# Start-up rework: the constant-table load, the first weight cast, the normalisation scales on Pool, and one later weight cast moved between queues, engines and slots

A Trainium2 kernel in raw Bass, reviewed for correctness before it was run.

## The reference

~~~python
import numpy as np
import jax
import jax.numpy as jnp
def _softmax(x, axis=-1):
    return jax.nn.softmax(x, axis=axis)
def _gelu(x):
    return jax.nn.gelu(x, approximate=True)
def _silu(x):
    return jax.nn.silu(x)
def _sigmoid(x):
    return jax.nn.sigmoid(x)
def _layernorm(x, axis=-1, eps=1e-05):
    m = jnp.mean(x, axis=axis, keepdims=True)
    v = jnp.var(x, axis=axis, keepdims=True)
    return (x - m) / jnp.sqrt(v + eps)
def _scatter_add(tgt, idx, src, axis=0):
    return tgt.at[idx].add(src)
def _segment_sum(src, seg, n):
    return jax.ops.segment_sum(src, seg, n)
kernel_name = 'mk_macaron_d1_jaxref_r4_378d84'
def setup_inputs(seed: int=0):
    np.random.seed(seed)
    _w = jnp.asarray
    def _L0_attn_setup():
        import jax, jax.numpy as jnp
        import numpy as np
        import math
        B, L, D, N2 = (8, 1024, 256, 32)
        def s4d_kernel(log_dt, log_A_real, A_imag, C_real, C_imag, length):
            dt = jnp.exp(log_dt)[:, None]
            A = -jnp.exp(log_A_real) + 1j * A_imag
            dtA = A * dt
            C = (C_real + 1j * C_imag) * (jnp.exp(dtA) - 1.0) / A
            t = jnp.arange(length, dtype=jnp.float32)
            vand = jnp.exp(dtA[:, :, None] * t)
            K = 2.0 * jnp.einsum('dn,dnl->dl', C, vand).real
            return K
        key = jax.random.key(seed)
        ks = jax.random.split(key, 6)
        x = jax.random.normal(ks[0], (B, L, D), dtype=jnp.float32)
        log_dt = jax.random.uniform(ks[1], (D,), minval=math.log(0.001), maxval=math.log(0.1)).astype(jnp.float32)
        log_A_real = jnp.log(0.5 * jnp.ones((D, N2), jnp.float32))
        A_imag = math.pi * jnp.broadcast_to(jnp.arange(N2, dtype=jnp.float32), (D, N2))
        C_real = jax.random.normal(ks[2], (D, N2), dtype=jnp.float32)
        C_imag = jax.random.normal(ks[3], (D, N2), dtype=jnp.float32)
        W = jax.random.normal(ks[4], (D, D), dtype=jnp.float32) / jnp.sqrt(jnp.float32(D))
        b = jax.random.normal(ks[5], (D,), dtype=jnp.float32) * 0.01
        return dict(x=x, log_dt=log_dt, log_A_real=log_A_real, A_imag=A_imag, C_real=C_real, C_imag=C_imag, W=W, b=b)
    _L0_attn_in = _L0_attn_setup()
    def _L0_ffn_setup():
        import jax, jax.numpy as jnp
        import numpy as np
        D_IN, D_HID = (256, 1024)
        def _ternary(key, shape):
            return jax.random.randint(key, shape, -1, 2).astype(jnp.float32)
        def _tlin(x, w, s):
            return jnp.einsum('bsi,oi->bso', x, w) * s
        key = jax.random.key(seed)
        ks = jax.random.split(key, 12)
        inv = lambda fan: 1.0 / np.sqrt(fan).astype(np.float32)
        return {'x': jax.random.normal(ks[0], (4, 512, D_IN), dtype=jnp.float32), 'w1_w': _ternary(ks[1], (D_HID, D_IN)), 'w1_s': jax.random.uniform(ks[2], (D_HID,), dtype=jnp.float32) * inv(D_IN), 'w2_w': _ternary(ks[3], (D_HID, D_IN)), 'w2_s': jax.random.uniform(ks[4], (D_HID,), dtype=jnp.float32) * inv(D_IN), 'h1_w': _ternary(ks[5], (D_HID, D_HID)), 'h1_s': jax.random.uniform(ks[6], (D_HID,), dtype=jnp.float32) * inv(D_HID), 'h2_w': _ternary(ks[7], (D_HID, D_HID)), 'h2_s': jax.random.uniform(ks[8], (D_HID,), dtype=jnp.float32) * inv(D_HID), 'w3_w': _ternary(ks[9], (D_IN, D_HID)), 'w3_s': jax.random.uniform(ks[10], (D_IN,), dtype=jnp.float32) * inv(D_HID)}
    _L0_ffn_in = _L0_ffn_setup()
    _d = {'L0_attn_x': _L0_attn_in['x'], 'L0_attn_log_dt': _L0_attn_in['log_dt'], 'L0_attn_log_A_real': _L0_attn_in['log_A_real'], 'L0_attn_A_imag': _L0_attn_in['A_imag'], 'L0_attn_C_real': _L0_attn_in['C_real'], 'L0_attn_C_imag': _L0_attn_in['C_imag'], 'L0_attn_W': _L0_attn_in['W'], 'L0_attn_b': _L0_attn_in['b'], 'L0_ffn_w1_w': _L0_ffn_in['w1_w'], 'L0_ffn_w1_s': _L0_ffn_in['w1_s'], 'L0_ffn_w2_w': _L0_ffn_in['w2_w'], 'L0_ffn_w2_s': _L0_ffn_in['w2_s'], 'L0_ffn_h1_w': _L0_ffn_in['h1_w'], 'L0_ffn_h1_s': _L0_ffn_in['h1_s'], 'L0_ffn_h2_w': _L0_ffn_in['h2_w'], 'L0_ffn_h2_s': _L0_ffn_in['h2_s'], 'L0_ffn_w3_w': _L0_ffn_in['w3_w'], 'L0_ffn_w3_s': _L0_ffn_in['w3_s']}
    _x0 = _d['L0_attn_x']
    _d['L0_attn_x'] = jax.random.normal(jax.random.fold_in(jax.random.key(seed), 1), (4, 1024, 256), dtype=_x0.dtype)
    del _x0
    return _d
def reference(L0_attn_x, L0_attn_log_dt, L0_attn_log_A_real, L0_attn_A_imag, L0_attn_C_real, L0_attn_C_imag, L0_attn_W, L0_attn_b, L0_ffn_w1_w, L0_ffn_w1_s, L0_ffn_w2_w, L0_ffn_w2_s, L0_ffn_h1_w, L0_ffn_h1_s, L0_ffn_h2_w, L0_ffn_h2_s, L0_ffn_w3_w, L0_ffn_w3_s):
    def _L0_attn_ref(x, log_dt, log_A_real, A_imag, C_real, C_imag, W, b):
        import jax, jax.numpy as jnp
        import numpy as np
        import math
        B, L, D, N2 = (8, 1024, 256, 32)
        def s4d_kernel(log_dt, log_A_real, A_imag, C_real, C_imag, length):
            dt = jnp.exp(log_dt)[:, None]
            A = -jnp.exp(log_A_real) + 1j * A_imag
            dtA = A * dt
            C = (C_real + 1j * C_imag) * (jnp.exp(dtA) - 1.0) / A
            t = jnp.arange(length, dtype=jnp.float32)
            vand = jnp.exp(dtA[:, :, None] * t)
            K = 2.0 * jnp.einsum('dn,dnl->dl', C, vand).real
            return K
        Bb, Ll, Dd = x.shape
        K = s4d_kernel(log_dt, log_A_real, A_imag, C_real, C_imag, Ll)
        n_fft = 2 * Ll
        x_t = jnp.transpose(x, (0, 2, 1))
        k_f = jnp.fft.rfft(K, n=n_fft)
        x_f = jnp.fft.rfft(x_t, n=n_fft)
        y = jnp.fft.irfft(x_f * k_f[None], n=n_fft)[:, :, :Ll]
        y = jnp.transpose(y, (0, 2, 1))
        y = jax.nn.gelu(y, approximate=False)
        return y @ W.T + b
    def _L0_ffn_ref(x, w1_w, w1_s, w2_w, w2_s, h1_w, h1_s, h2_w, h2_s, w3_w, w3_s):
        import jax, jax.numpy as jnp
        import numpy as np
        D_IN, D_HID = (256, 1024)
        def _ternary(key, shape):
            return jax.random.randint(key, shape, -1, 2).astype(jnp.float32)
        def _tlin(x, w, s):
            return jnp.einsum('bsi,oi->bso', x, w) * s
        h = jax.nn.silu(_tlin(x, w1_w, w1_s)) * _tlin(x, w2_w, w2_s)
        h = jax.nn.gelu(_tlin(h, h1_w, h1_s), approximate=False)
        h = jax.nn.gelu(_tlin(h, h2_w, h2_s), approximate=False)
        return _tlin(h, w3_w, w3_s)
    x = L0_attn_x
    x = x + 0.5 * _L0_ffn_ref(_layernorm(x, axis=-1), L0_ffn_w1_w, L0_ffn_w1_s, L0_ffn_w2_w, L0_ffn_w2_s, L0_ffn_h1_w, L0_ffn_h1_s, L0_ffn_h2_w, L0_ffn_h2_s, L0_ffn_w3_w, L0_ffn_w3_s)
    x = x + _L0_attn_ref(_layernorm(x, axis=-1), L0_attn_log_dt, L0_attn_log_A_real, L0_attn_A_imag, L0_attn_C_real, L0_attn_C_imag, L0_attn_W, L0_attn_b)
    x = x + 0.5 * _L0_ffn_ref(_layernorm(x, axis=-1), L0_ffn_w1_w, L0_ffn_w1_s, L0_ffn_w2_w, L0_ffn_w2_s, L0_ffn_h1_w, L0_ffn_h1_s, L0_ffn_h2_w, L0_ffn_h2_s, L0_ffn_w3_w, L0_ffn_w3_s)
    return x
_drawn_inputs = setup_inputs
def setup_inputs(seed=0):
    import zlib
    import numpy as np
    out = dict(_drawn_inputs(seed))
    spreads = {'L0_attn_log_A_real': (-0.6931471824645996, 0.2)}
    factors = {}
    for name, (base, spread) in spreads.items():
        noise = np.random.default_rng([zlib.crc32(name.encode()), seed]).standard_normal(out[name].shape)
        drawn = base * np.exp(spread * noise) if base else spread * noise
        out[name] = jnp.asarray(drawn.astype(out[name].dtype))
    for name, factor in factors.items():
        out[name] = (out[name] * factor).astype(out[name].dtype)
    return out
~~~

## The kernel before

This version passed the check below.

Parts that the change does not touch are left out, as marked.

~~~python
import math
from contextlib import ExitStack
import numpy as np
from concourse import mybir
P = 128
D = 256
HID = 1024
KH = HID // P
B = 4
L = 1024
NB = L // P
NT = B * NB
CH = 512
TPC = CH // P
NC = B * L // CH
PASSES = 2 * NC
NS = 32
DG = 64
F = 2 * P
EPS = 1e-5
F32 = mybir.dt.float32
F16 = mybir.dt.float16
I32 = mybir.dt.int32
ALU = mybir.AluOpType
ACT = mybir.ActivationFunctionType
AXX = mybir.AxisListType.X
E0, E1, E2 = 10, 7, 8
EQ = 12
EX, ED, EI, EY, EG, EW = 10, 12, 18, 0, 6, 10
EP, EK, EC = 12, 9, 12
POWERS = [P * j for j in range(1, NB)] + [1 << s for s in range(7)]
NP = len(POWERS)
# ... lines 33 to 36 left out
TWO_PI = 2.0 * math.pi
MAGIC = 12582912.0
PI_MAX = 3.1415925
# ... lines 40 to 43 left out
C_ID = 0
C_MASK = 128
C_NMASK = 129
C_HALF = 130
C_POW = 138
C_DA = 160
C_DB = 288
C_IR = 416
C_II = 544
C_WC = 672
C_WD = 928
C_END = 1184
def constants():
    c = np.zeros((P, C_END))
    c[:, C_ID:C_ID + P] = np.eye(P)
    t = np.arange(P)[:, None]
    f = np.arange(P)[None, :]
    cos = np.cos(2 * np.pi * ((f * t) % F) / F)
    sin = np.sin(2 * np.pi * ((f * t) % F) / F)
    alt = (-1.0) ** t[:, 0]
    c[:, C_DA:C_DA + P] = cos
    c[:, C_DB:C_DB + P] = -sin
    c[:, C_DB] = alt
    ft = np.arange(P)[:, None] * (P + np.arange(P)[None, :]) % F
    c[:, C_IR:C_IR + P] = 2.0 / F * np.cos(2 * np.pi * ft / F)
    c[0, C_IR:C_IR + P] = alt / F
    c[:, C_II:C_II + P] = -2.0 / F * np.sin(2 * np.pi * ft / F)
    c[0, C_II:C_II + P] = 1.0 / F
    for half in range(2):
        lt = np.arange(P)[:, None] + P * half
        co = np.cos(2 * np.pi * ((lt * f) % F) / F)
        si = -np.sin(2 * np.pi * ((lt * f) % F) / F)
# ... lines 76 to 80 left out
    c[1:, C_NMASK] = -1.0
    c[:, C_HALF:C_HALF + 2 * TPC] = -0.5
    c[:, C_POW:C_POW + NP] = POWERS
    return c.astype(np.float32)
def transforms16(c):
    out = []
    for lo, hi, e in ((C_DA, C_WC, np.repeat([ED, EI], 2 * P)), (C_WC, C_END, EC)):
        d = c[:, lo:hi].astype(np.float64) * 2.0 ** e
        high = d.astype(np.float16)
        out += [high, (d - high).astype(np.float16)]
    return np.concatenate(out, axis=1)
SLOTS = 26
H1, H2, REST = 0, 8, 16
MIXED = [("u", 0), ("u", 1), ("u", 2), ("u", 3), ("d", 0), ("u", 4), ("u", 5), ("d", 1), ("u", 6), ("u", 7)]
UPS = [REST + n for n, (what, _) in enumerate(MIXED) if what == "u"]
DOWNS = [REST + n for n, (what, _) in enumerate(MIXED) if what == "d"]
MIXED_GATES = [sum(what == "u" for what, _ in MIXED[:n + 1]) - 1 for n in range(len(MIXED))]
USES = [(what, m, l) for what, m in MIXED for l in range(2 if what == "u" else 1)]
EARLY = 3
WEIGHT_PIECES = 11
P_WH, P_W3 = 2, 10
STAGES = 4
POOL_CASTS = (1, 3, 5, 7, 9)
ACT_CASTS = (0, 2, 4, 6, 8, 10)
def T(i, s):
    return KH + SLOTS * i + s
CAST_AT = {2: 3, 4: 6, 6: 12, 8: 14, 10: 16}
SAME_AT = [T(13, s) for s in (9, 10, 14, 25)] + [T(14, s) for s in (2, 3, 10, 11, 12, 25)] + [T(15, 3)]
AGAIN = {13: ((0, 1), (2, 3, 4, 5)), 14: ((), (6, 7, 8, 9, 10))}
SIN_AT = 28
PROJECTION_AT = 17
FIRST = 5
def norm_slots(i):
    if i == 0:
        return 1, (8, 11), (9, 12)
    if i == FIRST - 1 or i > FIRST and (i - FIRST) % 2 == 0:
        return 5, (7, 11), (8, 12)
    return 2, (4, 7), (5, 8)
TAPS_HIGH_AT, TAPS_LOW_AT = T(3, 9), T(3, 11)
SPECTRUM_AT = T(3, 13), T(3, 15), T(3, 20), T(3, 23)
IMAGINARY_AT = T(3, 14), T(3, 16), T(3, 22), T(3, 25)
SPECTRUM_OUT_AT = T(3, 15), T(3, 20), T(4, 2), T(4, 3)
XN_AT, XHIGH_AT, XLOW_AT, XDFT_AT, XOUT_AT = (9, 10), 10, 11, (15, 15, 16, 18), (16, 17, 18, 20)
PRODUCTS_AT, SUM_AT, YHIGH_AT, YLOW_AT, INVERSE_AT = 25, 13, 14, 15, (19, 20)
GELU_AT, GLOW_AT = (20, 23), 25
PROJECT_AT, RESIDUAL_AT = (0, 1, 2, 3), (1, 2, 3, 4)
BIAS_AT = 14
SUMS_AT, SCALES_AT = (3, 4), 6
BESIDE = [0, 500, 2000, 2700, 2700, 2700, 2000, 6800] + [0, 500, 2000, 2700, 2700, 2700, 1500, 1000]
BESIDE += [200, 200, 200, 200, 1300, 200, 200, 1300, 200, 7300]
ROUNDS = (range(0, 2), range(2, 4))
RC = 16
FACTORS_HIGH_AT, FACTORS_LOW_AT = T(1, 25), T(2, 3)
SPREAD_AT = ((T(2, 8), T(2, 10), T(2, 20), T(3, 2)), (T(2, 10), T(2, 12), T(2, 23), T(3, 3)))
HALF_AT = ((T(2, 12), T(2, 14), T(3, 4), T(3, 6)), (T(2, 13), T(2, 15), T(3, 5), T(3, 7)))
MIX = ((0, 0), (0, 1), (1, 0))
N_FFN_SPLITS = PASSES * 3 * KH
N_SPLITS = N_FFN_SPLITS + 1 + 2 + 1 + 2 * B * 5
# ... lines 139 to 141 left out
class Strand:
    def __init__(self, steps):
        self.steps, self.at, self.owed, self.over = steps, 0, 0.0, False
    def run(self, slot, time=None):
        self.owed = 1.0 if time is None else min(self.owed + time, time)
        while not self.over and self.at <= slot and self.owed > 0:
            said = next(self.steps, None)
            if said is None:
                self.over = True
            elif isinstance(said, At):
                self.at = said.slot
            elif time is not None:
                self.owed -= said
class Waits:
# ... lines 156 to 161 left out
class Chain:
    def __init__(self, e, w, sem):
        self.e, self.w, self.sem, self.n = e, w, sem, 0
    def done(self, ins):
        ins.then_inc(self.sem, 1)
        self.n += 1
        return self.n
    def after(self, n=None):
        self.w.wait_ge(self.sem, self.n if n is None else n)
    def mul(self, o, a, b):
        self.after()
# ... lines 173 to 210 left out
def build_program(nc, x, w12, wh, w3, sc, s3, bias, wt, ks, cst, cst16, out):
    with ExitStack() as ctx:
        def sb(name, shape, dt=F32):
            return ctx.enter_context(nc.sbuf_tensor(name, shape, dt))
        def sem(name):
            return ctx.enter_context(nc.semaphore(name))
        wall = sb("wall", [P, 22528], F16)
        W12 = wall[:, 0:4096].rearrange("p (h l k n) -> p h l k n", h=2, l=2, k=2)
        WH = wall[:, 4096:20480].rearrange("p (l q k n) -> p l q k n", l=2, q=4, k=KH)
        W3 = wall[:, 20480:22528].rearrange("p (k n) -> p k n", k=KH)
        hab = sb("hab", [P, 2, KH, 2, CH], F16)
        h0 = sb("h0", [P, 2, 2, CH], F16)
        xr = sb("xr", [P, NT, D])
        xnp = sb("xnp", [P, TPC, D])
        sil = sb("sil", [P, 2, CH])
        ht = sb("ht", [P, 3, CH])
        g3 = sb("g3", [P, 3, NB, D])
        arena = sb("arena", [P, 10880])
        g16b = sb("g16b", [P, NB * P])
        cs = sb("cs", [P, C_END])
        wts = sb("wts", [P, 2, D])
        s3b = sb("s3b", [P, D])
        bb = sb("bb", [P, D])
        scr = sb("scr", [P, 4, KH])
        scf = sb("scf", [P, 4, KH])
        st6 = sb("st6", [P, 3, TPC, 6])
        mv = sb("mv", [P, 3, TPC, 2])
        rs = sb("rs", [P, 3, TPC])
        rn = sb("rn", [P, 3, TPC])
        bad = sb("bad", [P, 12])
        los = sb("los", [P, N_SPLITS])
        one = sb("one", [P, 1])
        one2 = sb("one2", [P, 1])
        one3 = sb("one3", [P, 1])
        tot = sb("tot", [P, 2])
        flag = sb("flag", [1, 1], I32)
        def pair16(flat):
            return flat.bitcast(F16).rearrange("p (h n) -> p h n", h=2)
        ident = cs[:, C_ID:C_ID + P]
        dft16 = cs[:, C_DA:C_WC].bitcast(F16).rearrange("p (h n) -> p h n", h=2)
        win16 = cs[:, C_WC:C_END].bitcast(F16).rearrange("p (h n) -> p h n", h=2)
        w16 = wts[:, :, :].rearrange("p k n -> p (k n)").bitcast(F16).rearrange("p (h k n) -> p h k n", h=2, k=2)
        stage = g3[:, :, :, :].rearrange("p c n d -> p (c n d)")
        pm = [[stage[:, 1024 * (2 * e + n):1024 * (2 * e + n + 1)].bitcast(F16).rearrange("p (o d g x) -> p o d g x", o=4, d=8, g=4)
               for n in range(2)] for e in range(2)]
        again = [arena[:, 2048 * i:2048 * (i + 1)] for i in range(2)]
        junk = arena[:, 4096:5120].bitcast(F16)
        xflat = xnp[:, 0:2, :].rearrange("p t d -> p (t d)")
        xpair = xnp[:, 2:4, :].rearrange("p t d -> p (t d)").bitcast(F16)
        kt = xr[:, 3 * NB:4 * NB, :]
        small = xr[:, 20:24, :].rearrange("p n d -> p (n d)")
        wt_raw = xr[:, 3 * TPC:3 * TPC + 2, :].rearrange("p k n -> p (k n)")
        ai, cr, ci = (small[:, 64 * i:64 * (i + 1)] for i in range(3))
# ... lines 264 to 266 left out
        s_ = [small[:, 448 + 64 * i:512 + 64 * i] for i in range(9)]
        mm = cs[:, C_POW:C_POW + NP].unsqueeze(2).to_broadcast([P, NP, DG])
        zs = [arena[:, 9088:9088 + W14], arena[:, 9984:9984 + W14]]
        pb = stage[:, 4096:6144].bitcast(F16).rearrange("p (o n) -> p o n", o=4)
        qf = [[arena[:, 4096 * e + 1024 * q:4096 * e + 1024 * (q + 1)].rearrange("p (d r) -> p d r", d=RC)
               for q in range(2)] for e in range(2)]
# ... lines 273 to 287 left out
        MAIN, WARM = 5, 14
        psf = [ctx.enter_context(nc.psum_tensor(f"psf{i}", [P, CH], F32)) for i in range(MAIN)]
        pss = [ctx.enter_context(nc.psum_tensor(f"pss{i}", [P, CH], F32)) for i in range(8 - MAIN)]
        xv = x.rearrange("b (n p) d -> p (b n) d", p=P)
        ov = out.rearrange("b (n p) d -> p (b n) d", p=P)
        pieces = [(w12[:, 2048 * i:2048 * (i + 1)], wall[:, 2048 * i:2048 * (i + 1)]) for i in range(2)]
        pieces += [(wh[:, 2048 * i:2048 * (i + 1)], wall[:, 4096 + 2048 * i:4096 + 2048 * (i + 1)]) for i in range(8)]
        pieces += [(w3, wall[:, 20480:22528])]
        def stage_of(i):
            k = i % STAGES
            return kt.rearrange("p j d -> p (j d)") if k == 3 else stage[:, 2048 * k:2048 * (k + 1)]
        s_x = [sem(f"s_x{i}") for i in range(NC)]
        s_x0a, s_cst, s_scl, s_ks, s_s3, s_bb, s_wt, s_dft = (sem(f"s_{n}") for n in (
            "x0a", "cst", "scl", "ks", "s3", "bb", "wt", "dft"))
        s_w0 = [sem(f"s_w0{i}") for i in range(2)]
        s_st = [sem(f"s_st{i}") for i in range(STAGES)]
        s_again = [sem(f"s_again{i}") for i in range(2)]
        s_out = [sem(f"s_out{i}") for i in range(NC)]
        s_cast, s_castp, s_cast2, s_same = sem("s_cast"), sem("s_castp"), sem("s_cast2"), sem("s_same")
        s_up, s_hid, s_down = sem("s_up"), sem("s_hid"), sem("s_down")
        s_silu, s_gate, s_gelu, s_hi, s_lo = (sem(f"s_{n}") for n in ("silu", "gate", "gelu", "hi", "lo"))
        s_y, s_xup, s_sc, s_init = sem("s_y"), sem("s_xup"), sem("s_sc"), sem("s_init")
        s_ln, s_lnc, s_rs, s_rsc = sem("s_ln"), sem("s_lnc"), sem("s_rs"), sem("s_rsc")
        s_nrm, s_phi, s_plo, s_t0 = sem("s_nrm"), sem("s_phi"), sem("s_plo"), sem("s_t0")
        s_tr = sem("s_tr")
        s_dve, s_pool = sem("s_dve"), sem("s_pool")
        s_ed, s_sin, s_half = sem("s_ed"), sem("s_sin"), sem("s_half")
        s_xn, s_xhi, s_yhi, s_ghi = sem("s_xn"), sem("s_xhi"), sem("s_yhi"), sem("s_ghi")
        s_pm, s_rnd, s_kt = ([sem(f"s_{n}{e}") for e in range(2)] for n in ("pm", "rnd", "kt"))
        s_spec, s_gd, s_xd, s_xf, s_inv, s_cg, s_proj = (sem(f"s_{n}") for n in (
            "spec", "gd", "xd", "xf", "inv", "cg", "proj"))
        s_c0, s_xb = sem("s_c0"), sem("s_xb")
        s_fl, s_flag = sem("s_fl"), sem("s_flag")
        s_turn, s_moved, s_chain = sem("s_turn"), sem("s_moved"), sem("s_chain")
        def tile(i, l, m):
            return 3 * KH * i + KH * l + m
        def bank_use(i, what, n=0):
            if what == "up":
                return 34 * i - 2 + USES.index(("u", n // 2, n % 2)) if i else n
            if what == "hid":
                return 16 + 34 * i + n
            return 34 * i + 32 + (USES.index(("d", n, 0)) if i + 1 < PASSES else n)
        def bank_free(n):
            if n < 16:
                return (s_gate if n % 2 else s_silu), n // 2 + 1
            i, s = divmod(n - 16, 34)
            if s < 16:
# ... lines 335 to 466 left out
        def dve_program(e):
# ... lines 468 to 518 left out
            def norm_first():
                w.wait_ge(s_rs, 2)
                for t in range(TPC):
                    e.tensor_scalar(xnp[:, t, :], rows_of(0)[:, t, :], mv[:, 0, t, 0:1], rs[:, 0, t:t + 1],
# ... lines 523 to 547 left out
            def taps():
                yield At(T(0, 14))
                w.wait_ge(s_cst, 16)
                w.wait_ge(s_ed, 1)
                yield from decays(ch)
# ... lines 553 to 581 left out
            def spectrum(q):
                msk, nms = cs[:, C_MASK:C_MASK + 1], cs[:, C_NMASK:C_NMASK + 1]
                go = [g3[:, i, 2 * q:2 * q + 2, :].rearrange("p j d -> p (j d)") for i in range(3)]
                bc, gd = pss[q % 2], gds[q % 2]
                w.wait_ge(s_spec, 2 * q + 2)
                w.wait_ge(s_gd, q + 1)
                ch.done(e.tensor_scalar(go[0], bc[:, :], msk, None, ALU.mult))
                ch.done(e.scalar_tensor_tensor(
                    out=go[1], in0=bc[:, :], scalar=nms, in1=gd, op0=ALU.mult, op1=ALU.add))
# ... lines 591 to 609 left out
            def products(u):
# ... lines 611 to 616 left out
                for c in (1, 2):
                    muls, total = {}, None
                    order = [("m", 0), ("m", 1)]
                    for j in range(2, NB):
                        order += [("m", j), ("a", j - 1)]
                    order.append(("a", NB - 1))
                    for kind, j in order:
                        ti = max(j - 1, 0) % 2
                        gj = g3[:, c, j, ds].unsqueeze(1).to_broadcast([P, NB - j, P])
                        tv = tmps[ti][:, 0:(NB - j) * P].rearrange("p (n d) -> p n d", n=NB - j) if j else None
                        if kind == "m" and j == 0:
                            total = ch.done(e.tensor_tensor(acc[:, c], xf[:, c], gj, ALU.mult))
# ... lines 629 to 679 left out
            def fixed(i, s):
# ... lines 681 to 683 left out
                if t == KH - 1:
                    w.wait_ge(s_s3, 16)
                    e.tensor_scalar(s3b[:, :], s3b[:, :], 0.5 * 2.0 ** -E2, None, ALU.mult).then_inc(s_sc, 1)
                if t == PROJECTION_AT + 2:
                    w.wait_ge(s_half, 1)
# ... lines 689 to 706 left out
                    if u % 2 and s == BIAS_AT:
                        time += bias_rows(u // 2)
                    for half in range(2):
                        if s == GLOW_AT:
                            time += gelu_low(u, half)
                if u % 2 == 0 and 0 <= u // 2 - 1 < B and s in RESIDUAL_AT:
                    time += residual(u // 2 - 1, RESIDUAL_AT.index(s))
                if 0 <= i < PASSES - 1:
                    at_sums, _, at_low = norm_slots(i)
                    if s == at_sums:
                        time += sums(i + 1)
                    for k in range(2):
                        if s == at_low[k]:
                            time += norm_low(i + 1, k)
                return time
            def slot(i, s):
                now["slot"] = T(i, s)
                quota = (0 if s < 0 or i < FIRST - 1 and s in UPS else BESIDE[s]) - fixed(i, s)
                strand.run(now["slot"], quota)
            e.memset(one[:, :], 1.0).then_inc(s_init, 1)
            e.memset(hab[:, 1, 0, 0, :], 0.0).then_inc(s_init, 1)
            sums(0)
            norm_first()
            w.wait_ge(s_w0[1], 16)
            e.tensor_scalar(wall[:, 1024:2048], stage[:, 1024:2048], 1.0, None, ALU.mult).then_inc(s_cast2, 1)
            for k in range(2):
                low_first(k)
            w.wait_ge(s_scl, 16)
            for n, e2 in enumerate((-E0, E1 - E0, -E1, -E2)):
                e.tensor_scalar(scf[:, n, :], scr[:, n, :], 2.0 ** e2, None, ALU.mult).then_inc(s_sc, 1)
            w.wait_ge(s_sc, 4)
            for m in range(KH):
                gate(0, m)
                if m:
                    split_low(tile(0, 0, m - 1))
                if m + 1 == KH:
                    split_low(tile(0, 0, m))
                slot(0, m - KH)
            for i in range(PASSES):
                for s in range(2 * KH):
                    split_low(tile(i, 1, s))
                    slot(i, s)
                if i + 1 < PASSES:
                    behind = tile(i + 1, 0, 0)
                    for n, (what, m) in enumerate(MIXED):
                        if what == "u":
                            gate(i + 1, m)
                        last = tile(i + 1, 0, MIXED_GATES[n]) - (what == "u" and m + 1 < KH)
# ... lines 755 to 760 left out
                else:
                    assert strand.over
                    w.wait_ge(s_lo, N_FFN_SPLITS)
                    ch.after()
                    e.tensor_tensor(los[:, :], los[:, :], los[:, :], ALU.mult).then_inc(s_fl, 1)
                    w.wait_ge(s_fl, 1)
                    e.tensor_scalar(los[:, :], los[:, :], 1e30, None, ALU.is_lt).then_inc(s_fl, 1)
                    w.wait_ge(s_fl, 2)
                    e.reduce_sum(tot[:, 0:1], los[:, :], AXX).then_inc(s_fl, 1)
                    e.reduce_sum(tot[:, 1:2], bad[:, 0:WEIGHT_PIECES], AXX).then_inc(s_fl, 1)
                    w.wait_ge(s_fl, 4)
                    e.tensor_tensor(tot[:, 0:1], tot[:, 0:1], tot[:, 1:2], ALU.subtract).then_inc(s_fl, 1)
                    for g in range(len(groups(i))):
                        down(i, g)
                        if g == 0:
                            w.wait_ge(s_fl, 6)
                            e.tensor_scalar(flag[:, :], pss[0][0:1, 0:1], float(P * N_SPLITS), None,
                                            ALU.not_equal).then_inc(s_flag, 1)
        def pool_program(e):
            w = Waits(e)
            ch = Chain(e, w, s_pool)
            now = {"slot": 0}
            def scales_of(i):
                r, n = rs[:, 0, :], 4 * i - 2
                w.wait_ge(s_ln, 8 * (i + 1))
                w.wait_ge(s_cst, 16)
                e.tensor_scalar(r, mv[:, 0, :, 1], EPS, 1.0, ALU.add, ALU.mult).then_inc(s_rs, 1)
                if i:
                    e.tensor_scalar(rn[:, 0, :], mv[:, 0, :, 0], -1.0, 0.0, ALU.mult, ALU.add).then_inc(s_rs, 1)
                w.wait_ge(s_rs, n + 2 if i else 1)
                e.tensor_tensor(r, r, cs[:, C_HALF:C_HALF + TPC], ALU.pow).then_inc(s_rs, 1)
                if i:
                    w.wait_ge(s_rs, n + 3)
                    e.tensor_tensor(rn[:, 0, :], rn[:, 0, :], r, ALU.mult).then_inc(s_rs, 1)
            def conv_scales(b):
                r, n = rs[:, 1:3, :], rn[:, 1:3, :]
                rf, nf = (t.rearrange("p s t -> p (s t)") for t in (r, n))
                w.wait_ge(s_lnc, 2 * NB * (b + 1))
                e.tensor_scalar(r, mv[:, 1:3, :, 1], EPS, 1.0, ALU.add, ALU.mult).then_inc(s_rsc, 1)
                e.tensor_scalar(n, mv[:, 1:3, :, 0], -1.0, 0.0, ALU.mult, ALU.add).then_inc(s_rsc, 1)
                w.wait_ge(s_rsc, 4 * b + 2)
                e.tensor_tensor(rf, rf, cs[:, C_HALF:C_HALF + NB], ALU.pow).then_inc(s_rsc, 1)
                w.wait_ge(s_rsc, 4 * b + 3)
                e.tensor_tensor(nf, nf, rf, ALU.mult).then_inc(s_rsc, 1)
            def cast(p):
                w.wait_ge(s_st[p % STAGES], st_count(p))
                e.tensor_copy(pieces[p][1], stage_of(p)).then_inc(s_castp, 1)
            def powers():
                yield At(mark["z"][0])
                w.wait_ge(s_cast, len(ACT_CASTS))
                w.wait_ge(s_cast2, 1)
                for o in range(4):
                    ch.done(e.memset(stage[:, 1024 * o:1024 * (o + 1)], 0.0))
                pmark["zero"] = now["slot"], ch.n
                yield 4000
                w.wait_ge(s_dve, mark["z"][1])
                for n, c in enumerate(ROUNDS[0]):
                    for time in doubled(ch, 0, c):
                        yield 2.2 * time
                    for time in halves(ch, 0, n):
                        pmark["qlo", n] = now["slot"], ch.n
                        yield 2.2 * time
# ... lines 823 to 832 left out
                ch.after()
                total = ch.done(e.tensor_tensor(
                    acc[:, 0], xf[:, 0], g3[:, 0, 0, ds].unsqueeze(1).to_broadcast([P, NB, P]), ALU.mult))
                yield 2600
                for j in range(1, NB):
                    tv = tmps[2][:, 0:(NB - j) * P].rearrange("p (n d) -> p n d", n=NB - j)
                    ch.after(total)
                    k = ch.done(e.tensor_tensor(
                        tv, xf[:, 0, 0:NB - j], g3[:, 0, j, ds].unsqueeze(1).to_broadcast([P, NB - j, P]), ALU.mult))
                    yield 300 + 2.3 * P * (NB - j)
                    ch.after(k)
                    add = e.tensor_tensor(acc[:, 0, j:NB], acc[:, 0, j:NB], tv, ALU.add)
                    if j + 1 == NB:
                        add.then_inc(s_c0, 1)
                    else:
                        total = ch.done(add)
                    yield 300 + 2.3 * P * (NB - j)
                pmark["products", u] = now["slot"], ch.n
            def beside():
                yield from powers()
                for u in range(2 * B):
                    yield from first_products(u)
            strand = Strand(beside())
            scales_of(0)
            cast(1)
            w.wait_ge(s_ks, 16)
            for n, _ in enumerate(rates(ch)):
                if n == 3:
                    cast(3)
            ch.after()
            e.memset(one3[:, :], 0.0).then_inc(s_ed, 1)
            for n, _ in enumerate(angles(ch)):
                if n == 1:
                    scales_of(1)
                if n < 3:
                    cast((5, 7, 9)[n])
            pmark["angles"] = 0, ch.n
            for i in range(PASSES):
                for s in range(SLOTS):
                    now["slot"] = T(i, s)
                    if 0 < i < PASSES - 1 and s == norm_slots(i)[0]:
                        scales_of(i + 1)
                    b = (i - FIRST + 1) // 2
                    if (i - FIRST) % 2 and s == SCALES_AT and 0 <= b < B:
                        conv_scales(b)
                    strand.run(now["slot"], 1700 if s in UPS else 3400)
            assert strand.over
        def act_program(e):
            w = Waits(e)
            def cast_first():
                w.wait_ge(s_w0[0], 16)
                e.activation(wall[:, 0:1024], stage[:, 0:1024], ACT.Copy).then_inc(s_cast, 1)
            def cast(p):
                w.wait_ge(s_st[p % STAGES], st_count(p))
# ... lines 887 to 911 left out
            def norm(i, k):
                w.wait_ge(s_rs, 4 * i + 2)
                w.wait_ge(s_t0, 2)
                w.wait_ge(s_plo, 2 * i + k)
# ... lines 916 to 998 left out
            def slot(i, s):
                t = T(i, s)
                for p, at in CAST_AT.items():
                    if t == at:
                        cast(p)
# ... lines 1004 to 1010 left out
                            norm(i + 1, k)
                for strand in strands:
                    strand.run(t)
                if t == TAPS_HIGH_AT:
                    taps_high()
                if t in IMAGINARY_AT:
                    spectrum(IMAGINARY_AT.index(t))
                u = i - FIRST
                if 0 <= u + 1 < 2 * B:
                    for part in range(2):
                        if s == XN_AT[part]:
                            x_normed(u + 1, part)
                    if s == XHIGH_AT:
                        x_high(u + 1)
                    for n in range(4):
                        if s == XOUT_AT[n]:
                            x_out(u + 1, n)
                if 0 <= u < 2 * B:
                    if s == YHIGH_AT:
                        y_high(u)
                    for half in range(2):
                        if s == GELU_AT[half]:
                            gelu_high(u, half)
            w.wait_ge(s_init, 2)
            e.activation(one2[:, :], hab[:, 1, 0, 0, 0:1], ACT.Silu)
            cast_first()
            for k in range(2):
                high_first(k)
            for m in range(KH):
                silu(0, m)
                if m:
                    split_high(tile(0, 0, m - 1))
                if m + 1 == KH:
                    split_high(tile(0, 0, m))
                slot(0, m - KH)
            for i in range(PASSES):
                for s in range(2 * KH):
                    gelu(i, s)
                    split_high(tile(i, 1, s))
                    slot(i, s)
                if i + 1 < PASSES:
                    behind = tile(i + 1, 0, 0)
                    for n, (what, m) in enumerate(MIXED):
                        if what == "u":
                            silu(i + 1, m)
                        last = tile(i + 1, 0, MIXED_GATES[n]) - (what == "u" and m + 1 < KH)
                        while behind <= last:
# ... lines 1058 to 1061 left out
        def pe_program(e):
            w = Waits(e)
            side_free = [None] * 3
            def main(n):
                if n >= MAIN:
# ... lines 1067 to 1073 left out
            def first_rows():
                w.wait_ge(s_cst, 16)
                banks = [side(k, s_plo, k + 1) for k in range(2)]
                for t in range(TPC):
# ... lines 1078 to 1082 left out
            def up(i, m):
                ms = slice(P * (m % 4), P * (m % 4 + 1))
                w.wait_ge(*cast_of(m // 4))
                for l in range(2):
                    bank = main(bank_use(i, "up", 2 * m + l))
                    if l:
                        w.wait_ge(s_cast2, 1)
                    for k in range(2):
                        for part in range(2):
# ... lines 1092 to 1226 left out
                if g == 0:
                    w.wait_ge(s_fl, 5)
                    e.matmul(side(0, s_flag, 1)[0:1, 0:1], tot[:, 0:1], one[:, :], start=True,
                             stop=True).then_inc(s_fl, 1)
            assert all(strand.over for strand in strands)
        def sp_program(e):
            w = Waits(e)
            def load_piece(p):
                if p >= STAGES:
                    w.wait_ge(*cast_of(p - STAGES))
                    if p == STAGES:
                        w.wait_ge(s_cast2, 1)
                e.dma_start(stage_of(p), pieces[p][0]).then_inc(s_st[p % STAGES], 16)
            def load_x(c):
                e.dma_start(xr[:, TPC * c:TPC * (c + 1), :], xv[:, TPC * c:TPC * (c + 1), :]).then_inc(s_x[c], 16)
            def turn(i):
                for k in range(2):
                    w.wait_ge(s_plo, 2 * i + k + 1)
                    w.wait_ge(s_up, 2 * KH * i)
                    e.dma_start_transpose(h0[:, k, :, :].rearrange("p h (t n) -> p (h t) n", t=TPC),
                                          xpair).then_inc(s_tr, 16)
            e.dma_start(xr[:, 0:2, :], xv[:, 0:2, :]).then_inc(s_x0a, 16)
            e.dma_start(xr[:, 2:4, :], xv[:, 2:4, :]).then_inc(s_x[0], 16)
            e.dma_start(cs[:, 0:C_DA], cst[:, 0:C_DA]).then_inc(s_cst, 16)
            for h in range(2):
                e.dma_start(stage[:, 1024 * h:1024 * (h + 1)], w12[:, 1024 * h:1024 * (h + 1)]).then_inc(s_w0[h], 16)
            e.dma_start(small[:, 0:320], ks).then_inc(s_ks, 16)
            e.dma_start(scr[:, :, :].rearrange("p a k -> p (a k)"), sc).then_inc(s_scl, 16)
            for p in range(1, STAGES):
                load_piece(p)
            load_x(1)
            load_piece(4)
            e.dma_start(s3b[:, :], s3.unsqueeze(0).to_broadcast([P, D])).then_inc(s_s3, 16)
            e.dma_start(bb[:, :], bias.unsqueeze(0).to_broadcast([P, D])).then_inc(s_bb, 16)
            e.dma_start(wt_raw, wt).then_inc(s_wt, 16)
            for p in range(5, WEIGHT_PIECES):
                load_piece(p)
            e.dma_start(cs[:, C_DA:C_END].bitcast(F16), cst16).then_inc(s_dft, 16)
            load_x(2)
            def load_again(p):
                if p >= 2:
                    w.wait_ge(s_same, p - 1)
                else:
                    w.wait_ge(s_dve, mark["ylo", 2 * B - 1][1])
                e.dma_start(again[p % 2], pieces[p][0]).then_inc(s_again[p % 2], 16)
            for i in range(PASSES):
                if i == 4:
# ... lines 1274 to 1294 left out
        def general(e, me):
            steps = {"turn": 0, "moved": 0, "before": None}
            ch = Chain(e, Waits(e), s_chain)
            def mine(who, n=1):
# ... lines 1299 to 1324 left out
            w3v = w3.rearrange("p (k n) -> p k n", k=KH)
            wtile = wall[:, 0:4096].bitcast(F32)
            w12f = wtile[:, 0:512].rearrange("p (l k n) -> p l k n", l=2, k=2)
            whf = wtile[:, 0:1024].rearrange("p (k n) -> p k n", k=KH)
            w3f = wtile.rearrange("p (k n) -> p k n", k=KH)
            wtf = wts[:, :, :].rearrange("p k n -> p (k n)")
            pmf = [stage[:, 512 * q:512 * (q + 1)].rearrange("p (d g x) -> p d g x", d=8, g=4) for q in range(2)]
            xnc = arena[:, 8832:9856]
            gbs = [arena[:, 9856:10880], g16b[:, :]]
# ... lines 1334 to 1337 left out
            def table_steps():
                move(cs[:, C_DA:C_END], cst[:, C_DA:C_END])
                move(small[:, 0:320], ks)
                move(wtf, wt)
                if mine("dve"):
                    e.tensor_scalar(s3b[:, :], s3b[:, :], 2.0 ** E2, None, ALU.mult).then_inc(s_turn, 1)
                chained([angle_steps()])
                if mine("act", 2):
# ... lines 1346 to 1348 left out
                if mine("dve"):
                    e.memset(stage[:, 0:1024], 0.0).then_inc(s_turn, 1)
                for c in range(8):
                    if c % 2 == 0:
# ... lines 1353 to 1367 left out
                for q in range(4):
                    if mine("pe"):
                        for n, w0 in enumerate((C_WC, C_WD)):
                            for lo, hi in ((0, 2),) if q else ((0, 1), (1, 2)):
                                a, z = 2 * q + lo, 2 * q + hi
                                ins = e.matmul(pss[n][:, D * lo:D * hi], cs[:, w0 + P:w0 + 2 * P], kt[:, a:z, :],
                                               start=True, stop=(a == 0))
                                if a:
                                    ins = e.matmul(pss[n][:, D * lo:D * hi], cs[:, w0:w0 + P], kt[:, a - 1:z - 1, :],
                                                   start=False, stop=True)
                        ins.then_inc(s_turn, 1)
                    if mine("act"):
                        e.activation(gds[0], pss[1][:, :], ACT.Copy).then_inc(s_turn, 1)
                    if mine("dve", 3):
                        go = [g3[:, i, 2 * q:2 * q + 2, :].rearrange("p j d -> p (j d)") for i in range(3)]
                        msk, nms = cs[:, C_MASK:C_MASK + 1], cs[:, C_NMASK:C_NMASK + 1]
                        e.tensor_scalar(go[0], pss[0][:, :], msk, None, ALU.mult).then_inc(s_turn, 1)
                        e.scalar_tensor_tensor(out=go[1], in0=pss[0][:, :], scalar=nms, in1=gds[0],
                                               op0=ALU.mult, op1=ALU.add).then_inc(s_turn, 1)
                        e.scalar_tensor_tensor(out=go[2], in0=gds[0], scalar=msk, in1=pss[0][:, :],
                                               op0=ALU.mult, op1=ALU.add).then_inc(s_turn, 1)
            def moment_steps(rows, at, n):
# ... lines 1390 to 1400 left out
                if mine("pool"):
                    e.tensor_tensor(flat, flat, cs[:, C_HALF:C_HALF + TPC * n], ALU.pow).then_inc(s_turn, 1)
            def feed_forward(c):
                rows = xr[:, TPC * c:TPC * (c + 1), :]
# ... lines 1405 to 1456 left out
            def convolution(b):
                rows = xr[:, NB * b:NB * (b + 1), :]
                moment_steps(rows, 1, 2)
                for dh in range(2):
# ... lines 1461 to 1466 left out
                    for half in range(2):
                        if mine("pe"):
                            for part, w0 in enumerate((C_DA, C_DB)):
                                ins = e.matmul(pss[part][:, :], cs[:, w0:w0 + P], xnc[:, CH * half:CH * (half + 1)],
                                               start=True, stop=True)
                            ins.then_inc(s_turn, 1)
# ... lines 1473 to 1495 left out
                    for half in range(2):
                        if mine("pe"):
                            for n in range(4):
                                for q, (part, w0) in enumerate(((2, C_IR), (1, C_II))):
                                    ins = e.matmul(pss[half][:, P * n:P * (n + 1)], acc[:, part, 4 * half + n, :],
                                                   cs[:, w0:w0 + P], start=(q == 0), stop=(q == 1))
                            ins.then_inc(s_turn, 1)
                        if mine("act"):
# ... lines 1504 to 1562 left out
def kernel(**inputs):
# ... lines 1564 to 1569 left out
    arrays = {
# ... lines 1571 to 1580 left out
        "ks": np.concatenate([by_state(a[t + s]) for s in ("A_imag", "C_real", "C_imag")]
                             + [np.broadcast_to(a[t + "log_dt"].reshape(4, 1, DG), (4, NS, DG)).reshape(P, DG)]
                             + [by_state(a[t + "log_A_real"])], axis=1),
        "cst": constants(),
    }
    arrays["cst16"] = transforms16(arrays["cst"])
    nc = bacc.Bacc("TRN2", target_bir_lowering=False, num_devices=1)
    args = [nc.dram_tensor(n, v.shape, F16 if v.dtype == np.float16 else F32, kind="ExternalInput").ap()
            for n, v in arrays.items()]
    args.append(nc.dram_tensor("out", (B, L, D), F32, kind="ExternalOutput").ap())
# ... lines 1591 to 1594 left out
~~~

## The change

The change shortens the time before the first matmul. The constant table's load moves from the SP queue to the ACT queue, so the first weight loads are issued sooner. Pool builds its own small tensor of -0.5 exponents, so the first normalisation scales no longer wait for that table. The second half of the first weight piece is cast on Pool instead of Vector, and ACT's cast of piece 4 moves two slots later, out of the first gated tiles.

~~~diff
--- before.py
+++ after.py
@@ -103,9 +103,9 @@
 POOL_CASTS = (1, 3, 5, 7, 9)
 ACT_CASTS = (0, 2, 4, 6, 8, 10)
 def T(i, s):
     return KH + SLOTS * i + s
-CAST_AT = {2: 3, 4: 6, 6: 12, 8: 14, 10: 16}
+CAST_AT = {2: 3, 4: 8, 6: 12, 8: 14, 10: 16}
 SAME_AT = [T(13, s) for s in (9, 10, 14, 25)] + [T(14, s) for s in (2, 3, 10, 11, 12, 25)] + [T(15, 3)]
 AGAIN = {13: ((0, 1), (2, 3, 4, 5)), 14: ((), (6, 7, 8, 9, 10))}
 SIN_AT = 28
 PROJECTION_AT = 17
@@ -236,8 +236,9 @@
         st6 = sb("st6", [P, 3, TPC, 6])
         mv = sb("mv", [P, 3, TPC, 2])
         rs = sb("rs", [P, 3, TPC])
         rn = sb("rn", [P, 3, TPC])
+        half = sb("half", [P, TPC])
         bad = sb("bad", [P, 12])
         los = sb("los", [P, N_SPLITS])
         one = sb("one", [P, 1])
         one2 = sb("one2", [P, 1])
@@ -307,8 +308,9 @@
         s_up, s_hid, s_down = sem("s_up"), sem("s_hid"), sem("s_down")
         s_silu, s_gate, s_gelu, s_hi, s_lo = (sem(f"s_{n}") for n in ("silu", "gate", "gelu", "hi", "lo"))
         s_y, s_xup, s_sc, s_init = sem("s_y"), sem("s_xup"), sem("s_sc"), sem("s_init")
         s_ln, s_lnc, s_rs, s_rsc = sem("s_ln"), sem("s_lnc"), sem("s_rs"), sem("s_rsc")
+        s_halved = sem("s_halved")
         s_nrm, s_phi, s_plo, s_t0 = sem("s_nrm"), sem("s_phi"), sem("s_plo"), sem("s_t0")
         s_tr = sem("s_tr")
         s_dve, s_pool = sem("s_dve"), sem("s_pool")
         s_ed, s_sin, s_half = sem("s_ed"), sem("s_sin"), sem("s_half")
@@ -726,10 +728,8 @@
             e.memset(one[:, :], 1.0).then_inc(s_init, 1)
             e.memset(hab[:, 1, 0, 0, :], 0.0).then_inc(s_init, 1)
             sums(0)
             norm_first()
-            w.wait_ge(s_w0[1], 16)
-            e.tensor_scalar(wall[:, 1024:2048], stage[:, 1024:2048], 1.0, None, ALU.mult).then_inc(s_cast2, 1)
             for k in range(2):
                 low_first(k)
             w.wait_ge(s_scl, 16)
             for n, e2 in enumerate((-E0, E1 - E0, -E1, -E2)):
@@ -782,21 +782,22 @@
             now = {"slot": 0}
             def scales_of(i):
                 r, n = rs[:, 0, :], 4 * i - 2
                 w.wait_ge(s_ln, 8 * (i + 1))
-                w.wait_ge(s_cst, 16)
                 e.tensor_scalar(r, mv[:, 0, :, 1], EPS, 1.0, ALU.add, ALU.mult).then_inc(s_rs, 1)
                 if i:
                     e.tensor_scalar(rn[:, 0, :], mv[:, 0, :, 0], -1.0, 0.0, ALU.mult, ALU.add).then_inc(s_rs, 1)
                 w.wait_ge(s_rs, n + 2 if i else 1)
-                e.tensor_tensor(r, r, cs[:, C_HALF:C_HALF + TPC], ALU.pow).then_inc(s_rs, 1)
+                w.wait_ge(s_halved, 1)
+                e.tensor_tensor(r, r, half[:, :], ALU.pow).then_inc(s_rs, 1)
                 if i:
                     w.wait_ge(s_rs, n + 3)
                     e.tensor_tensor(rn[:, 0, :], rn[:, 0, :], r, ALU.mult).then_inc(s_rs, 1)
             def conv_scales(b):
                 r, n = rs[:, 1:3, :], rn[:, 1:3, :]
                 rf, nf = (t.rearrange("p s t -> p (s t)") for t in (r, n))
                 w.wait_ge(s_lnc, 2 * NB * (b + 1))
+                w.wait_ge(s_cst, 16)
                 e.tensor_scalar(r, mv[:, 1:3, :, 1], EPS, 1.0, ALU.add, ALU.mult).then_inc(s_rsc, 1)
                 e.tensor_scalar(n, mv[:, 1:3, :, 0], -1.0, 0.0, ALU.mult, ALU.add).then_inc(s_rsc, 1)
                 w.wait_ge(s_rsc, 4 * b + 2)
                 e.tensor_tensor(rf, rf, cs[:, C_HALF:C_HALF + NB], ALU.pow).then_inc(s_rsc, 1)
@@ -852,9 +853,12 @@
                 yield from powers()
                 for u in range(2 * B):
                     yield from first_products(u)
             strand = Strand(beside())
+            e.memset(half[:, :], -0.5).then_inc(s_halved, 1)
             scales_of(0)
+            w.wait_ge(s_w0[1], 16)
+            e.tensor_copy(wall[:, 1024:2048], stage[:, 1024:2048]).then_inc(s_cast2, 1)
             cast(1)
             w.wait_ge(s_ks, 16)
             for n, _ in enumerate(rates(ch)):
                 if n == 3:
@@ -1030,8 +1034,9 @@
                         y_high(u)
                     for half in range(2):
                         if s == GELU_AT[half]:
                             gelu_high(u, half)
+            e.dma_start(cs[:, 0:C_DA], cst[:, 0:C_DA]).then_inc(s_cst, 16)
             w.wait_ge(s_init, 2)
             e.activation(one2[:, :], hab[:, 1, 0, 0, 0:1], ACT.Silu)
             cast_first()
             for k in range(2):
@@ -1246,9 +1251,8 @@
                     e.dma_start_transpose(h0[:, k, :, :].rearrange("p h (t n) -> p (h t) n", t=TPC),
                                           xpair).then_inc(s_tr, 16)
             e.dma_start(xr[:, 0:2, :], xv[:, 0:2, :]).then_inc(s_x0a, 16)
             e.dma_start(xr[:, 2:4, :], xv[:, 2:4, :]).then_inc(s_x[0], 16)
-            e.dma_start(cs[:, 0:C_DA], cst[:, 0:C_DA]).then_inc(s_cst, 16)
             for h in range(2):
                 e.dma_start(stage[:, 1024 * h:1024 * (h + 1)], w12[:, 1024 * h:1024 * (h + 1)]).then_inc(s_w0[h], 16)
             e.dma_start(small[:, 0:320], ks).then_inc(s_ks, 16)
             e.dma_start(scr[:, :, :].rearrange("p a k -> p (a k)"), sc).then_inc(s_scl, 16)
~~~

## The check

The check is the build for the chip, then a run in the instruction-level simulator with its race detector on. The run must end, and the outputs must be finite and agree with the reference within bounds. The ways it can end:

A. it passes
B. a data race: two accesses to the same memory (SBUF, PSUM or DRAM) that nothing orders, a PSUM bank conflict among them
C. a semaphore race: a wait that different increments can meet, or an increment or clear that is not ordered with a wait and can change what the wait sees
D. deadlock or hang: instructions wait on each other for ever, whether the build finds the cycle, the simulator stops, or the run times out
E. NaN or inf turns up in an output or on the way
F. wrong values: finite, but they differ from the reference by more than the check allows
G. a read of memory that was never written or still holds another tile's data, or an access out of bounds
H. the build refuses the kernel: no space, an operand or instruction that the hardware rules do not allow, or a check of the builder such as low-precision accumulation
I. the chip stops the program with an error

## The review, before the run

**Constant table `cs[:, 0:C_DA]`.** The only writer is the DMA now issued by ACT, `e.dma_start(cs[:, 0:C_DA], cst[:, 0:C_DA]).then_inc(s_cst, 16)`. Every reader needs an ordering on `s_cst`.
- PE: `first_rows` opens with `w.wait_ge(s_cst, 16)`. Safe.
- DVE: `taps` has `w.wait_ge(s_cst, 16)` before `decays(ch)`. Safe.
- Pool, `conv_scales`: the wait has been added. Safe.
- Pool, `scales_of`: it now reads `half` and no longer needs the table.
- Pool, `angles(ch)`: this is the doubtful reader.

`mm = cs[:, C_POW:C_POW + NP]`, broadcast to `[P, NP, DG]`, lies in columns 138 to 151 of this table. The two `zs` buffers have the width of one angle per power and channel. The first step of `angles` should therefore multiply the imaginary rate by `mm`. Its body is not shown.

Before the change, `scales_of(0)` made Pool wait for `s_cst` ahead of everything else. Now Pool's waits before the first step of `angles` are:
- `s_ln` 8 and `s_rs`, which rest on the x loads and Pool itself
- `s_halved`, Pool itself
- `s_w0[1]`
- `s_st[1]` and `s_st[3]` for `cast(1)` and `cast(3)`
- `s_ks` 16
- Pool's own chain

None of these follows from the table load. `cast(5)` after the first step adds `s_st[1]`. That load follows `s_cast` 1, `s_cast2` 1 and Pool's cast of piece 1, and none of those reads the table.

The first indirect order comes at `n == 1`. `scales_of(1)` waits for `s_ln` 16, from DVE's `sums(1)` at slot (0, 1), after gates fed by PE, after `first_rows`. The first two steps of `angles` have already been issued by then. The wait in `conv_scales` comes passes later.

`rates`, `angles` and `decays` all take only a chain, and DVE places its table wait outside `decays`. A wait hidden inside `angles` is therefore unlikely. It would also have made the new one in `conv_scales` redundant.

In time the table very likely lands first, since it heads the ACT queue and Pool still has `rates` to do. Values should be right, but nothing orders the read. The Trainium skill's DMA page says that only the full completion count means the data has landed, and Pool does not wait for that count.

**First weight piece.** Pool waits for `s_w0[1]`, copies `stage[:, 1024:2048]` to `wall[:, 1024:2048]` and raises `s_cast2` to 1. PE waits for it at `l == 1`. SP waits for it at `p == STAGES` before overwriting stage 0. `powers` waits for it before zeroing the stage. There is one increment and no other source. `tensor_copy` casts fp32 to fp16 just as the multiplication by 1.0 did.

**Scales.** `half` is written once and guarded by `s_halved`. `s_rs` still reaches 2 at pass 0 and gains 4 per later pass, so `norm_first` and `norm` still match.

**`CAST_AT`.** Piece 4 is the third quarter of the first hidden matrix, first needed at hidden tile 4. ACT casts it at t = 8 = T(0, 0), after `gelu(0, 0)`, which does not need it. ACT's casts keep the order 0, 2, 4, 6, 8, 10, so counts on `s_cast` stand. SP's load of piece 8 waits for this cast. Piece 8 is cast at t = 14, so no cycle forms.

**Deadlock.** Pool's copy needs only the x loads, DVE's `sums(0)` and `s_w0[1]`. DVE's `norm_first` needs only Pool's two `s_rs` increments. ACT issues the table load before any wait.

**Space.** The visible SBUF tensors sum to about 212,570 bytes per partition, against about 212,800 usable. `half` adds 16 bytes, or perhaps 32 with padding, so it fits narrowly. Semaphores number under the 256 on the core, of which some are reserved. ACT may issue hardware DMAs.

**Least trust:** Pool's `for n, _ in enumerate(angles(ch))`, which reads `mm` without the wait that `scales_of(0)` used to supply.

A 0.19, B 0.71, C 0.02, D 0.02, E 0.01, F 0.01, G 0.02, H 0.02, I 0.00

Forecast: B

## The result

The version failed with a data race.

~~~text
RaceCondition: Single-core race (core 0)
READ(cs) without proper synchronization with prior op WRITE(cs) that updates s_cst to 16, but this READ only waited on s_cst >= 0. The prior op is SDMA packets on HWDGE queue of Activation (qActDynamicHW) engines 0,1,2,3,4,5,6,7,8,9,10,11,12,13,14,15 (#0 on engine 0).
Prior Instruction I-5582 : ACT DMACopy out=[dt.float32@cs_set:[[1184, 128], [1, 160]]] in=[dt.float32@cst_set:[[1184, 128], [1, 160]]] queue=qActDynamicHW mode=Copy oob_is_err=True cce_op=AluOpType.bypass single_packet=False ant_dge_precooked=True  update:S[s_cst]+=16
Current Instruction I-4886 :  PL TensorTensor out=[dt.float32@arena_set:[[10880, 128], [1, 896]]] in=[dt.float32@xr_set+5824:[[8192, 128], [0, 14], [1, 64]], dt.float32@cs_set+138:[[1184, 128], [1, 14], [0, 64]]] op=AluOpType.mult  update:S[s_pool]++1
~~~

## The repair

A later version passed the same check. Against the failing version:

~~~diff
--- before.py
+++ after.py
@@ -859,18 +859,19 @@
             w.wait_ge(s_w0[1], 16)
             e.tensor_copy(wall[:, 1024:2048], stage[:, 1024:2048]).then_inc(s_cast2, 1)
             cast(1)
             w.wait_ge(s_ks, 16)
             for n, _ in enumerate(rates(ch)):
                 if n == 3:
                     cast(3)
             ch.after()
             e.memset(one3[:, :], 0.0).then_inc(s_ed, 1)
+            w.wait_ge(s_cst, 16)
             for n, _ in enumerate(angles(ch)):
                 if n == 1:
                     scales_of(1)
                 if n < 3:
                     cast((5, 7, 9)[n])
             pmark["angles"] = 0, ch.n
             for i in range(PASSES):
                 for s in range(SLOTS):
                     now["slot"] = T(i, s)
~~~

## Why

The fault is a wait that served several reads and was removed for the sake of one. Before the change, `scales_of` had `w.wait_ge(s_cst, 16)` ahead of its first instruction. Pool calls `scales_of(0)` before anything else that matters here, so everything Pool issued afterwards was ordered behind the load of `cs[:, 0:C_DA]`. The change gave `scales_of` its own exponents in `half` and dropped the wait. Of Pool's later reads of the same table, the one in `conv_scales` was given its own wait, and the one the tool names was left with no order.

The tool names one of those reads. It is a Pool `TensorTensor` with `op=AluOpType.mult`, and its second input is `cs_set+138:[[1184, 128], [1, 14], [0, 64]]`.
- `C_POW` is 138, `POWERS` holds 7 + 7 = 14 entries and `DG` is 64, so this operand is `mm`.
- The other input starts at `xr_set+5824`. `small` starts at 20 × 256 = 5120, and 5824 − 5120 = 704 = 448 + 64 × 4, which makes it `s_[4]`.
- The output is 14 × 64 = 896 elements of `arena`.

The write is the ACT DMA `out=[dt.float32@cs_set:[[1184, 128], [1, 160]]]`, which is columns 0 to 159 and includes 138 to 151. The tool says the read "only waited on s_cst >= 0".

Before `angles(ch)`, Pool now waits for `s_ln`, `s_rs`, `s_halved`, `s_w0[1]`, the stage loads of `cast(1)` and `cast(3)`, `s_ks`, and its own chain. None of these follows from the table's load. The first candidate for an indirect order is `scales_of(1)` at `n == 1`, through DVE and PE. The direct wait added in `conv_scales` belongs to a much later slot.

The repair is the single line `w.wait_ge(s_cst, 16)` between the memset of `one3` and `enumerate(angles(ch))`. It is a cure. The table load is the only increment of `s_cst` in the code shown, and Pool cannot issue the read before all 16 have arrived. No cycle follows, because ACT issues that DMA before its first wait. The line stands after the memset that raises `s_ed`, so that signal does not wait for the table. `scales_of(0)`, the cast of `wall[:, 1024:2048]`, `cast(1)` and `cast(3)` also stay ahead of the table wait, as the change intended.

The repaired version passes with `rates(ch)` unchanged and ahead of the new line, so the named read is not among the steps before the new line.

The rest of the change stayed as it was in the version that passed: `half` and `s_halved`, the cast of `wall[:, 1024:2048]` on Pool, the slot of piece 4, the load on ACT's queue, and the wait in `conv_scales`. None of it is the fault.

The evidence does not settle which step of `angles` issues the read, since its body is left out. Nor does it settle whether the simulated read would have returned right values, since the detector stopped the run.

## On a chip

Possibly, though rarely: the Trainium skill's DMA page says that only the semaphore's full count shows that all the data has landed, so a late table load would let Pool multiply by stale bytes and could give wrong convolution filters without an error. By the order of the code, the table heads ACT's queue while Pool first waits for several loads and runs `rates`, so the load would usually win. No chip run is shown.

## The review in hindsight

The review was right in both letter and place. The deciding step was to ask what else the removed wait had protected: "`scales_of(0)` made Pool wait for `s_cst` ahead of everything else". It then listed every wait left before `angles` and found none that follows from the table load. It also separated likely timing from order: "Values should be right, but nothing orders the read."

Two side arguments were weaker. It argued that a hidden wait in `angles` was unlikely partly because it "would also have made the new one in `conv_scales` redundant". The repaired version has just that: a wait before `angles` and the later one still in `conv_scales`, on the same engine. Redundancy was therefore poor evidence. The sounder sign was that `taps` places DVE's table wait outside the generator it guards.

It also leaned on the two `zs` buffers, at 9088 and 9984 of `arena`, to guess the product. The width fits, since the named output has 896 elements and the two buffers start 896 apart, but the tool shows that output at the start of `arena`, so it is neither buffer. Neither point touched the conclusion.

## What to carry to other kernels

When a wait is removed because its own reader no longer needs the data, list every later instruction which touches the same tensor, views and broadcasts included, on that engine and on engines that wait for its later signals, and find the wait that now covers each. A wait early in an engine's program guards everything behind it, so the function it stands in does not show its reach. A load that will very likely finish first is not an ordering; look for a wait for its full count, direct or through another engine that made it.
